# Byte-wide local node numbers for the transposed one-hot, broadcast to all partitions two blocks per DMA

A Trainium2 kernel in raw Bass, reviewed for correctness before it was run.

## The reference

~~~python
import numpy as np
import jax
import jax.numpy as jnp
def _softmax(x, axis=-1):
    return jax.nn.softmax(x, axis=axis)
def _gelu(x):
    return jax.nn.gelu(x, approximate=True)
def _silu(x):
    return jax.nn.silu(x)
def _sigmoid(x):
    return jax.nn.sigmoid(x)
def _layernorm(x, axis=-1, eps=1e-05):
    m = jnp.mean(x, axis=axis, keepdims=True)
    v = jnp.var(x, axis=axis, keepdims=True)
    return (x - m) / jnp.sqrt(v + eps)
def _scatter_add(tgt, idx, src, axis=0):
    return tgt.at[idx].add(src)
def _segment_sum(src, seg, n):
    return jax.ops.segment_sum(src, seg, n)
kernel_name = 'mk_gnn_preln_d2_gnn_r8_1e4cef'
def setup_inputs(seed: int=0):
    np.random.seed(seed)
    _w = jnp.asarray
    def _rec_inputs():
        import jax
        import jax.numpy as jnp
        _gk = jax.random.key(seed)
        x = -8.776e-05 + 1 * jax.random.normal(jax.random.fold_in(_gk, 1), (12500, 256), jnp.float32)
        _s = jax.random.randint(jax.random.fold_in(_gk, 2), (100000,), 0, 12500, jnp.int32)
        _d = jax.random.randint(jax.random.fold_in(_gk, 3), (100000,), 0, 12500, jnp.int32)
        _loop = jnp.arange(12500, dtype=jnp.int32)
        src = jnp.concatenate([_s, _d, _loop])
        dst = jnp.concatenate([_d, _s, _loop])
        _o = jnp.argsort(dst, stable=True)
        src = src[_o]
        dst = dst[_o]
        edge_type_16 = jax.random.randint(jax.random.fold_in(_gk, 12), (212500,), 0, 16, jnp.int32)
        edge_weight1 = jax.random.uniform(jax.random.fold_in(_gk, 13), (212500, 1), jnp.float32, 0.0, 1)
        return (x, src, dst, edge_type_16, edge_weight1)
    x, src, dst, edge_type_16, edge_weight1 = _rec_inputs()
    def _L0_gnn_setup():
        import jax, jax.numpy as jnp
        import numpy as np
        N = 2500
        E = 40000
        HID = 256
        HEADS = 8
        HD = HID // HEADS
        key = jax.random.key(seed)
        ks = jax.random.split(key, 12)
        scale = 1.0 / np.sqrt(HID).astype(np.float32)
        def lin_w(k):
            return jax.random.normal(k, (HID, HID), jnp.float32) * scale
        def lin_b(k):
            return jax.random.normal(k, (HID,), jnp.float32) * 0.01
        return {'h': jax.random.normal(ks[0], (N, HID), jnp.float32), 'Wq': lin_w(ks[1]), 'bq': lin_b(ks[2]), 'Wk': lin_w(ks[3]), 'bk': lin_b(ks[4]), 'Wv': lin_w(ks[5]), 'bv': lin_b(ks[6]), 'Wo': lin_w(ks[7]), 'bo': lin_b(ks[8]), 'rows': jax.random.randint(ks[9], (E,), 0, N), 'cols': jax.random.randint(ks[10], (E,), 0, N)}
    _L0_gnn_all = _L0_gnn_setup()
    _L0_gnn_in = {k: v for k, v in _L0_gnn_all.items() if k in ('Wq', 'bq', 'Wk', 'bk', 'Wv', 'bv', 'Wo', 'bo')}
    del _L0_gnn_all
    def _L1_gnn_setup():
        import jax, jax.numpy as jnp
        import numpy as np
        N_NODES = 6250
        N_EDGES = 100000
        NUM_RELS = 16
        FEAT = 256
        OUT = 256
        key = jax.random.key(seed)
        ks = jax.random.split(key, 7)
        h = jax.random.normal(ks[0], (N_NODES, FEAT), dtype=jnp.float32)
        norm = jax.random.uniform(ks[1], (N_EDGES, 1), dtype=jnp.float32)
        weight = jax.random.normal(ks[2], (NUM_RELS, FEAT, OUT), dtype=jnp.float32) * 0.05
        gate_weight = jax.random.normal(ks[3], (NUM_RELS, FEAT, 1), dtype=jnp.float32) * 0.05
        src = jax.random.randint(ks[4], (N_EDGES,), 0, N_NODES)
        dst = jax.random.randint(ks[5], (N_EDGES,), 0, N_NODES)
        rel_type = jax.random.randint(ks[6], (N_EDGES,), 0, NUM_RELS)
        return {'h': h, 'norm': norm, 'weight': weight, 'gate_weight': gate_weight, 'src': src, 'dst': dst, 'rel_type': rel_type}
    _L1_gnn_all = _L1_gnn_setup()
    _L1_gnn_in = {k: v for k, v in _L1_gnn_all.items() if k in ('weight', 'gate_weight')}
    del _L1_gnn_all
    return {'x': x, 'src': src, 'dst': dst, 'edge_type_16': edge_type_16, 'edge_weight1': edge_weight1, 'L0_gnn_Wq': _L0_gnn_in['Wq'], 'L0_gnn_bq': _L0_gnn_in['bq'], 'L0_gnn_Wk': _L0_gnn_in['Wk'], 'L0_gnn_bk': _L0_gnn_in['bk'], 'L0_gnn_Wv': _L0_gnn_in['Wv'], 'L0_gnn_bv': _L0_gnn_in['bv'], 'L0_gnn_Wo': _L0_gnn_in['Wo'], 'L0_gnn_bo': _L0_gnn_in['bo'], 'L1_gnn_weight': _L1_gnn_in['weight'], 'L1_gnn_gate_weight': _L1_gnn_in['gate_weight']}
def reference(x, src, dst, edge_type_16, edge_weight1, L0_gnn_Wq, L0_gnn_bq, L0_gnn_Wk, L0_gnn_bk, L0_gnn_Wv, L0_gnn_bv, L0_gnn_Wo, L0_gnn_bo, L1_gnn_weight, L1_gnn_gate_weight):
    import jax
    import jax.numpy as jnp
    def _L0_gnn_ref(h, Wq, bq, Wk, bk, Wv, bv, Wo, bo, rows, cols):
        import jax, jax.numpy as jnp
        import numpy as np
        N = 2500
        E = 40000
        HID = 256
        HEADS = 8
        HD = HID // HEADS
        n = h.shape[0]
        scaling = HD ** (-0.5)
        q = (h @ Wq + bq).reshape(n, HD, HEADS) * scaling
        k = (h @ Wk + bk).reshape(n, HD, HEADS)
        v = (h @ Wv + bv).reshape(n, HD, HEADS)
        s = jnp.einsum('edh,edh->eh', q[rows], k[cols])
        m = jax.ops.segment_max(s, rows, num_segments=n)
        e = jnp.exp(s - m[rows])
        z = jax.ops.segment_sum(e, rows, num_segments=n)
        attn = e / z[rows]
        out = jax.ops.segment_sum(attn[:, None, :] * v[cols], rows, num_segments=n)
        return out.reshape(n, -1) @ Wo + bo
    def _L1_gnn_ref(h, norm, weight, gate_weight, src, dst, rel_type):
        import jax, jax.numpy as jnp
        import numpy as np
        N_NODES = 6250
        N_EDGES = 100000
        NUM_RELS = 16
        FEAT = 256
        OUT = 256
        n_nodes = h.shape[0]
        all_msg = jnp.einsum('nf,rfo->rno', h, weight)
        msg = all_msg[rel_type, src] * norm
        all_gate = jnp.einsum('nf,rf->rn', h, gate_weight[..., 0])
        gate = jax.nn.sigmoid(all_gate[rel_type, src])[:, None]
        msg = msg * gate
        agg = jax.ops.segment_sum(msg, dst, num_segments=n_nodes)
        return jax.nn.relu(agg)
    h = jnp.maximum(_layernorm(x, axis=-1), 0.0)
    x = x + _L0_gnn_ref(h, L0_gnn_Wq, L0_gnn_bq, L0_gnn_Wk, L0_gnn_bk, L0_gnn_Wv, L0_gnn_bv, L0_gnn_Wo, L0_gnn_bo, src, dst)
    h = jnp.maximum(_layernorm(x, axis=-1), 0.0)
    x = x + _L1_gnn_ref(h, edge_weight1, L1_gnn_weight, L1_gnn_gate_weight, src, dst, edge_type_16)
    return x
_drawn_inputs = setup_inputs
def setup_inputs(seed=0):
    import zlib
    import numpy as np
    out = dict(_drawn_inputs(seed))
    spreads = {}
    factors = {'L0_gnn_bq': 64.0, 'L0_gnn_bk': 64.0, 'L0_gnn_bv': 5.826, 'L0_gnn_bo': 6.444}
    for name, (base, spread) in spreads.items():
        noise = np.random.default_rng([zlib.crc32(name.encode()), seed]).standard_normal(out[name].shape)
        drawn = base * np.exp(spread * noise) if base else spread * noise
        out[name] = jnp.asarray(drawn.astype(out[name].dtype))
    for name, factor in factors.items():
        out[name] = (out[name] * factor).astype(out[name].dtype)
    return out
~~~

## The kernel before

This version passed the check below.

Parts that the change does not touch are left out, as marked.

~~~python
import concourse.bass as bass
from concourse import mybir
from contextlib import ExitStack
F32 = mybir.dt.float32
F32R = mybir.dt.float32r
BF16 = mybir.dt.bfloat16
I32 = mybir.dt.int32
ALU = mybir.AluOpType
ACT = mybir.ActivationFunctionType
AX = mybir.AxisListType
P = 128
D = 256
C = D // P
H = 8
HD = D // H
R = 16
N = 12500
E = 212500
B = 14
PAIRS = B // 2
RING = 3
BLOCKS = -(-E // (P * B))
FULL = E // (P * B)
TAIL = E - FULL * P * B
TAIL_P, TAIL_B = TAIL // B, TAIL % B
TILES = -(-N // P)
COLUMNS = BLOCKS * B
PAD_NODE = 16384
ROW = 2 * D + H
AGG = D + H
EPS = 1e-5
NEG = -3e38
TINY = 1e-30
QG = [4, 4, 4, 2]
HALVES = (range(0, 8), range(8, 14))
GROUP_STEPS = 11
WEIGH_STEPS = 14
ANY_SEMS = ("any_ready", "any_filled", "any_kv_in", "any_q_in", "any_max_in", "any_acc_in", "any_max_out",
            "any_written", "any_grouped", "any_weighed", "any_put", "any_exps_got", "any_msg_in", "any_total_in",
            "any_total_out", "any_grouped_c", "any_added")
def row0(i):
    return N - P if isinstance(i, int) and i == TILES - 1 else i * P
def heads_apart(ap):
    return ap.rearrange("p (g h d) -> p g h d", h=H, d=HD)
def heads_inside(ap):
    return ap.rearrange("p (g d h) -> p g h d", h=H, d=HD)
def wait(eng, sem, value):
    if not isinstance(value, int) or value > 0:
        eng.wait_ge(sem, value)
def step(j, u, by=0):
    k = u + by
    return RING * (j + k // RING) + k % RING, k % RING, j + k // RING
def rounds(eng, body, count, unroll):
    for i in range(count):
        body(i // unroll, i % unroll)
def build(nc, x, src, dst, etype, eweight, wq, bq, wk, bk, wv, bv, wo, bo, wrel, wgate, out):
    def dram(name, shape, dt):
        return nc.dram_tensor(name, shape, dt, kind="Internal").ap()
    q_rows = dram("q_rows", [N + P, 2 * D], F32)
    local_rows = dram("local_rows", [BLOCKS, P * B], BF16)
    kv_rows = dram("kv_rows", [N, 2 * D], F32)
    agg_rows = dram("agg_rows", [N + P, AGG], F32)
    x1_rows = dram("x1_rows", [N, D], F32)
    msg_rows = dram("msg_rows", [N * R, D], F32)
    run_flags = dram("run_flags", [BLOCKS, 2 * P], F32)
    max_rows = dram("max_rows", [N + P, H], F32)
    acc_rows = dram("acc_rows", [N + P, D], F32)
    with ExitStack() as whole:
        def keep(name, shape, dt):
            return whole.enter_context(nc.sbuf_tensor(name, shape, dt))
        any_sems = {name: whole.enter_context(nc.semaphore(name)) for name in ANY_SEMS}
        ident = keep("ident", [P, P], F32)
        iota_row = keep("iota_row", [P, P], F32)
        iota_col = keep("iota_col", [P, 1], F32)
        eps = keep("eps", [P, 1], F32)
        src_idx = keep("src_idx", [P, BLOCKS, B], I32)
        msg_idx = keep("msg_idx", [P, BLOCKS, B], I32)
        weight = keep("weight", [P, BLOCKS, B], F32)
# ... lines 79 to 87 left out
        carry_row = keep("carry_row", [P, BLOCKS], F32)
        project(nc, x, src, dst, etype, eweight, wq, bq, wk, bk, wv, bv, q_rows, kv_rows, run_flags, local_rows, ident,
                iota_row, iota_col, eps, src_idx, msg_idx, weight, local, new_run, not_first, not_last, base,
                low_base, low_shift, is_last, carry_row, irregular)
        attend(nc, q_rows, kv_rows, run_flags, local_rows, agg_rows, ident, iota_row, iota_col, src_idx, local, new_run,
               not_first, not_last, base, is_last, carry_row)
        attend_any(nc, any_sems, q_rows, kv_rows, agg_rows, max_rows, irregular, ident, iota_row, iota_col, src_idx, local, base)
# ... lines 95 to 98 left out
def project(nc, x, src, dst, etype, eweight, wq, bq, wk, bk, wv, bv, q_rows, kv_rows, run_flags, local_rows, ident,
            iota_row, iota_col, eps, src_idx, msg_idx, weight, local, new_run, not_first, not_last, base, low_base, low_shift,
            is_last, carry_row, irregular):
    with ExitStack() as ctx:
        def sb(name, shape, dt=F32):
            return ctx.enter_context(nc.sbuf_tensor(name, shape, dt))
        def ps(name, shape, dt=F32):
            return ctx.enter_context(nc.psum_tensor(name, shape, dt))
        def sem(name):
            return ctx.enter_context(nc.semaphore(name))
# ... lines 109 to 111 left out
        b_q_in = sb("b_q_in", [P, D])
        b_k_in = sb("b_k_in", [P, D])
        b_q = sb("b_q", [P, D])
        b_kv = sb("b_kv", [P, 2 * D])
        xt = sb("xt", [P, 2, D])
        stats = sb("stats", [P, 2, 6])
        mv = sb("mv", [P, 2, 2])
        std = sb("std", [P, 2])
        rstd = sb("rstd", [P, 2])
        shift = sb("shift", [P, 2])
        ht = sb("ht", [P, 2, D])
        h_hi = sb("hp_hi", [P, 2, C, P], F32R)
        h_lo = sb("hp_lo", [P, 2, C, P], F32R)
        kv = sb("kv", [P, 2, 2 * D])
        qf = sb("qf", [P, 2, D])
        q2 = sb("q2", [P, 2, 2 * D], F32R)
        dst_rows = sb("dst_rows", [BLOCKS, P * B], I32)
        first_row = sb("first_row", [BLOCKS, 1])
        local_row = sb("local_row", [BLOCKS, P * B], BF16)
        dst_i = sb("dst_i", [P, BLOCKS, B], I32)
        type_i = sb("type_i", [P, BLOCKS, B], I32)
        dst_f = sb("dst_f", [P, BLOCKS, B])
        lasts = sb("lasts", [P, BLOCKS])
        before = sb("before", [P, BLOCKS])
        flags = sb("flags", [P, BLOCKS, 2])
        sel = sb("sel", [P, 2, P])
        ends = sb("ends", [P, 2, BLOCKS])
        first_f = sb("first_f", [P, BLOCKS])
        low_first = sb("low_first", [P, BLOCKS])
        tmp = sb("tmp", [P, BLOCKS])
        tmp2 = sb("tmp2", [P, BLOCKS])
        zeros = sb("zeros", [P, 2 * D])
        all_ones = sb("all_ones", [P, P])
        steps = sb("steps", [P, BLOCKS, B])
        faults = sb("faults", [P, BLOCKS, B])
        fault = sb("fault", [P, 2])
        fault_max = sb("fault_max", [P, 1])
# ... lines 149 to 164 left out
        hi_got, lo_got = sem("hi_got"), sem("lo_got")
        rows_set, rows_in, first_got, rows_got, rows_out = (sem("rows_set"), sem("rows_in"), sem("first_row_got"),
                                                            sem("local_row_got"), sem("rows_out"))
        kv_out = [sem(f"kv_out{i}") for i in range(2)]
        q_out = [sem(f"q_out{i}") for i in range(2)]
# ... lines 170 to 175 left out
        def _(sp):
            for c in range(C):
                sp.dma_start(w_all[:, c, 0:D], wq[c * P:(c + 1) * P, :]).then_inc(weights_in, 16)
                sp.dma_start(w_all[:, c, D:2 * D], wk[c * P:(c + 1) * P, :]).then_inc(weights_in, 16)
                sp.dma_start(w_all[:, c, 2 * D:3 * D], wv[c * P:(c + 1) * P, :]).then_inc(weights_in, 16)
            sp.dma_start(b_q_in[:, :], bq.partition_broadcast(P)).then_inc(weights_in, 16)
            sp.dma_start(b_k_in[:, :], bk.partition_broadcast(P)).then_inc(weights_in, 16)
            sp.dma_start(b_kv[:, D:2 * D], bv.partition_broadcast(P)).then_inc(weights_in, 16)
            def load_x(j, u):
                i = 2 * j + u
                wait(sp, h_got, i - 1)
                sp.nop(nofuse=True)
                sp.dma_start(xt[:, u, :], x[bass.ds(row0(i), P), :]).then_inc(x_in[u], 16)
            for i in range(4):
                load_x(i // 2, i % 2)
            sp.wait_ge(zeros_set, 1)
            sp.dma_start(q_rows[N:N + P, :], zeros[:, :]).then_inc(zeros_out, 16)
            sp.wait_ge(rows_set, 1)
            sp.dma_start(dst_rows[0:FULL, :], dst[0:FULL * P * B].rearrange("(s e) -> s e", e=P * B)
                         ).then_inc(rows_in, 16)
            sp.dma_start(dst_rows[FULL:BLOCKS, 0:TAIL], dst[FULL * P * B:E].rearrange("(s e) -> s e", s=1)
                         ).then_inc(rows_in, 16)
            for i in range(4, TILES):
                load_x(i // 2, i % 2)
                if i == 12:
                    sp.wait_ge(rows_got, 1)
                    sp.dma_start(local_rows[:, :], local_row[:, :]).then_inc(rows_out, 16)
            sp.wait_ge(zeros_out, 16)
            sp.wait_ge(rows_out, 16)
        @block.gpsimd
        def _(pool):
            pool.iota(iota_row[:, :], [[1, P]], base=0, channel_multiplier=0,
                      allow_small_or_imprecise_dtypes=True).then_inc(consts, 1)
            pool.iota(iota_col[:, :], [[0, 1]], base=0, channel_multiplier=1,
                      allow_small_or_imprecise_dtypes=True).then_inc(consts, 1)
            def store(j, u):
                i = 2 * j + u
                if isinstance(i, int) and i == TILES - 1:
                    pool.wait_ge(kv_out[1 - u], 16 * (TILES // 2))
                    pool.wait_ge(q_out[1 - u], 16 * (TILES // 2))
                wait(pool, kv_got, i + 1)
                pool.dma_start(kv_rows[bass.ds(row0(i), P), :], kv[:, u, :]).then_inc(kv_out[u], 16)
                wait(pool, lo_got, i + 1)
                pool.dma_start(q_rows[row0(i):row0(i) + P, :], q2[:, u, :].bitcast(F32)).then_inc(q_out[u], 16)
            rounds(pool, store, TILES, 2)
# ... lines 221 to 230 left out
        def _(act):
# ... lines 232 to 240 left out
            def normalise(i, u):
                act.wait_ge(mv_got, i + 1)
                nc.scalar.activation(std[:, u:u + 1], mv[:, u, 1:2], ACT.Sqrt, bias=eps[:, 0:1],
                                     scale=1.0).then_inc(std_got, 1)
                act.wait_ge(shift_got, i + 1)
                wait(act, hT_put, i - 1)
                nc.scalar.activation(ht[:, u, :], xt[:, u, :], ACT.Relu, bias=shift[:, u:u + 1],
                                     scale=rstd[:, u:u + 1]).then_inc(h_got, 1)
            def high_part(i, u):
# ... lines 250 to 305 left out
        def _(dve):
            nc.vector.memset(eps[:, :], EPS).then_inc(consts, 1)
            nc.vector.memset(zeros[:, :], 0.0).then_inc(zeros_set, 1)
            nc.vector.memset(dst_rows[:, :], PAD_NODE).then_inc(rows_set, 1)
            nc.vector.memset(dst_i[:, :, :], PAD_NODE).then_inc(lists_set, 1)
            nc.vector.memset(src_idx[:, :, :], 0).then_inc(lists_set, 1)
# ... lines 312 to 334 left out
            def low_part(i, u):
                dve.wait_ge(h_hi_got, i + 1)
                wait(dve, mm_done, i - 1)
                nc.vector.tensor_tensor(h_lo[:, u, :, :], hT_ps[u][:, :, :], h_hi[:, u, :, :].bitcast(F32),
                                        ALU.subtract).then_inc(h_lo_got, 1)
            dve.wait_ge(w_hi_got, 2 * C)
            for c in range(C):
                nc.vector.tensor_tensor(heads_apart(w_lo[:, c, 0:2 * D]), heads_inside(w_all[:, c, 0:2 * D]),
                                        heads_apart(w_hi[:, c, 0:2 * D].bitcast(F32)), ALU.subtract).then_inc(w_lo_got, 1)
                nc.vector.tensor_tensor(w_lo[:, c, 2 * D:3 * D], w_all[:, c, 2 * D:3 * D],
                                        w_hi[:, c, 2 * D:3 * D].bitcast(F32), ALU.subtract).then_inc(w_lo_got, 1)
            moments(0, 0, 0)
            affine(0, 0)
# ... lines 348 to 350 left out
            def body(j, u):
# ... lines 352 to 358 left out
                                               ALU.add).then_inc(q_got, 1)
                if two_more:
                    affine(i + 2, u)
                if not (isinstance(i, int) and i == TILES - 1):
                    low_part(i + 1, 1 - u)
                dve.wait_ge(mm_done, i + 1)
                if not isinstance(j, int) or j > 0:
                    dve.wait_ge(kv_out[u], 16 * j)
                nc.vector.tensor_tensor(kv[:, u, :], kv_ps[u][:, :], b_kv[:, :], ALU.add).then_inc(kv_got, 1)
                dve.wait_ge(hi_got, i + 1)
                nc.vector.tensor_tensor(q2[:, u, D:2 * D], qf[:, u, :], q2[:, u, 0:D].bitcast(F32),
                                        ALU.subtract).then_inc(lo_got, 1)
                if i == 8:
                    dve.wait_ge(rows_in, 32)
                    nc.vector.tensor_scalar(first_row[:, :], dst_rows[:, 0:1], float(N), None, ALU.min
                                            ).then_inc(first_got, 1)
                    dve.wait_ge(first_got, 1)
                    nc.vector.tensor_scalar(local_row[:, :].rearrange("s (t p) -> s p t", t=B),
                                            dst_rows[:, :].rearrange("s (p t) -> s p t", t=B), first_row[:, 0:1], None,
                                            ALU.subtract).then_inc(rows_got, 1)
            rounds(dve, body, TILES, 2)
            done = [0]
            def then(ins):
                done[0] += 1
                ins.then_inc(laid, 1)
            dve.wait_ge(lists_in, 16 * 4 * (3 if TAIL_B else 2))
            then(nc.vector.tensor_copy(dst_f[:, :, :], dst_i[:, :, :]))
            then(nc.vector.tensor_scalar(sel[:, 0, :], iota_col[:, 0:1].broadcast_to([P, P]), 0.0, None,
                                         ALU.is_equal))
            then(nc.vector.tensor_scalar(sel[:, 1, :], iota_col[:, 0:1].broadcast_to([P, P]), float(P - 1), None,
                                         ALU.is_equal))
            dve.wait_ge(laid, done[0])
            nc.vector.memset(before[0:1, 0:1], -1.0)
            nc.vector.tensor_copy(lasts[:, :], dst_f[:, :, B - 1]).then_inc(lasts_got, 1)
            then(nc.vector.scalar_tensor_tensor(msg_idx[:, :, :], src_idx[:, :, :], float(R), type_i[:, :, :],
                                                ALU.mult, ALU.add))
            first = dst_f[:, :, 0:1].broadcast_to([P, BLOCKS, B])
            final = dst_f[:, :, B - 1:B].broadcast_to([P, BLOCKS, B])
            then(nc.vector.tensor_tensor(new_run[:, :, 1:B], dst_f[:, :, 1:B], dst_f[:, :, 0:B - 1], ALU.not_equal))
            then(nc.vector.memset(new_run[:, :, 0:1], 1.0))
# ... lines 399 to 403 left out
            for mask in (new_run, not_first, not_last):
                then(nc.vector.tensor_scalar(mask[:, :, :], mask[:, :, :], NEG, None, ALU.mult))
            then(nc.vector.tensor_scalar(first_f[:, :], ends[:, 0, :], float(N), None, ALU.min))
            then(nc.vector.tensor_scalar(low_first[:, :], ends[:, 0, :], float(N - P), None, ALU.min))
            dve.wait_ge(laid, done[0])
            then(nc.vector.tensor_copy(base[:, :], first_f[:, :]))
            then(nc.vector.tensor_copy(low_base[:, :], low_first[:, :]))
            wide = [P, BLOCKS, B]
            then(nc.vector.tensor_tensor(local[:, :, :], dst_f[:, :, :], first_f[:, :].unsqueeze(2).broadcast_to(wide),
                                         ALU.subtract))
            then(nc.vector.tensor_tensor(tmp[:, :], ends[:, 1, :], first_f[:, :], ALU.subtract))
            then(nc.vector.tensor_tensor(carry_row[:, 1:BLOCKS], ends[:, 1, 0:BLOCKS - 1], first_f[:, 1:BLOCKS],
                                         ALU.subtract))
            then(nc.vector.memset(carry_row[:, 0:1], -1.0))
            then(nc.vector.tensor_tensor(tmp2[:, 1:BLOCKS], low_first[:, 0:BLOCKS - 1], low_first[:, 1:BLOCKS],
                                         ALU.subtract))
            then(nc.vector.memset(tmp2[:, 0:1], 0.0))
            dve.wait_ge(laid, done[0])
# ... lines 422 to 427 left out
            nc.vector.tensor_scalar(flags[:, :, :], flags[:, :, :], NEG, None, ALU.mult).then_inc(flags_got, 1)
            then(nc.vector.tensor_scalar(dst_f[:, :, :], dst_f[:, :, :], float(N), None, ALU.min))
            then(nc.vector.tensor_scalar(before[:, :], before[:, :], float(N), None, ALU.min))
            then(nc.vector.memset(all_ones[:, :], 1.0))
            dve.wait_ge(laid, done[0])
            then(nc.vector.tensor_tensor(steps[:, :, 1:B], dst_f[:, :, 1:B], dst_f[:, :, 0:B - 1], ALU.subtract))
            then(nc.vector.tensor_tensor(steps[:, :, 0], dst_f[:, :, 0], before[:, :], ALU.subtract))
            then(nc.vector.scalar_tensor_tensor(tmp[:, :], dst_f[:, :, B - 1], float(N - 1), first_f[:, :],
                                                ALU.min, ALU.subtract))
            dve.wait_ge(laid, done[0])
            then(nc.vector.scalar_tensor_tensor(faults[:, :, :], steps[:, :, :], 1.0, steps[:, :, :], ALU.subtract,
                                                ALU.mult))
            then(nc.vector.tensor_scalar(tmp2[:, :], tmp[:, :], float(P - 1), None, ALU.is_gt))
            dve.wait_ge(laid, done[0])
            nc.vector.tensor_reduce(fault[:, 0:1], faults[:, :, :], AX.XY, ALU.max).then_inc(fault_got, 1)
            nc.vector.tensor_reduce(fault[:, 1:2], tmp2[:, :], AX.X, ALU.max).then_inc(fault_got, 1)
            dve.wait_ge(ends_put, 2)
            nc.vector.tensor_reduce(fault_max[:, :], fault_ps[:, :], AX.X, ALU.max).then_inc(fault_got, 1)
            dve.wait_ge(fault_got, 3)
            nc.vector.tensor_scalar(irregular[:, :], fault_max[:, :], 0.5, None, ALU.is_gt)
def attend(nc, q_rows, kv_rows, run_flags, local_rows, agg_rows, ident, iota_row, iota_col, src_idx, local, new_run,
           not_first, not_last, base, is_last, carry_row):
    with ExitStack() as ctx:
        def sb(name, shape, dt=F32):
            return ctx.enter_context(nc.sbuf_tensor(name, shape, dt))
        def ps(name, shape, dt=F32):
            return ctx.enter_context(nc.psum_tensor(name, shape, dt))
        def sem(name):
            return ctx.enter_context(nc.semaphore(name))
        kv = [sb(f"kvg{u}", [P, B, ROW]) for u in range(RING)]
        q_win = [sb(f"q_win{u}", [P, 2 * D]) for u in range(2)]
        onehot = [sb(f"onehot{u}", [P, B, P]) for u in range(2)]
        local_wide = [sb(f"local_wide{u}", [P, P * B], BF16) for u in range(2)]
        onehotT = [sb(f"onehotT{u}", [P, B, P], F32R) for u in range(2)]
        one = sb("one", [P, 1])
        minus_row = sb("minus_row", [P, 1])
        score = sb("score", [P, H, B])
        starts = [sb(f"starts{u}", [P, H * B + 1]) for u in range(2)]
        run_fwd = sb("run_fwd", [P, H * B])
        run_max = sb("run_max", [P, H * B])
        list_flags = [sb(f"list_flags{u}", [H, 2 * P + 1]) for u in range(2)]
        list_fwd = sb("list_fwd", [H, 2, 2 * P])
        list_max = sb("list_max", [H, P, 2])
        seg_first = sb("seg_first", [P, H, B])
        seg_last = sb("seg_last", [P, H, B])
        seg_two = sb("seg_two", [P, H, B])
        seg_all = sb("seg_all", [P, H, B])
        arg = sb("arg", [P, H, B])
        drop = sb("drop", [H, 1])
        fade = sb("fade", [1, H])
        sums = [sb(f"sums{u}", [P, AGG]) for u in range(RING)]
# ... lines 479 to 490 left out
        flags_in = [sem(f"flags_in{u}") for u in range(2)]
        wide_in = [sem(f"wide_in{u}") for u in range(2)]
        agg_out = [sem(f"agg_out{u}") for u in range(RING)]
        tables_set = sem("tables_set")
        wide_got, oT_got, qe_put, prod_got = sem("wide_got"), sem("oT_got"), sem("qe_put"), sem("prod_got")
        dist_got, hot_got, starts_got = sem("dist_got"), sem("hot_got"), sem("starts_got")
        score_got, fwd_got, run_got = sem("score_got"), sem("fwd_got"), sem("run_got")
# ... lines 498 to 500 left out
        exp_got, fade_got, ev_got = sem("exp_got"), sem("fade_got"), sem("ev_got")
        agg_done, sums_got = sem("agg_done"), sem("sums_got")
        carry_put, carried_got = sem("carry_put"), sem("carried_got")
        block = ctx.enter_context(nc.Block())
        LAST = BLOCKS - 1
        TABLES = 7
        @block.sync
        def _(sp):
            firsts = {}
            def store(i):
                u = i % RING
                sp.wait_ge(sums_got, i + 1)
                if i > 0:
                    sp.wait_ge(agg_out[(i - 1) % RING], 16 * ((i - 1) // RING + 1))
                sp.nop(nofuse=True)
                sp.dma_start(agg_rows[bass.ds(firsts.pop(i), P), :], sums[u][:, :]).then_inc(agg_out[u], 16)
            def loads(i):
                v = i % 2
                wait(sp, oT_got, i - 1)
                sp.nop(nofuse=True)
                sp.dma_start(local_wide[v][:, :], local_rows[i:i + 1, :].broadcast_to([P, P * B])
                             ).then_inc(wide_in[v], 16)
                wait(sp, qe_put, len(QG) * (i - 1))
                sp.nop(nofuse=True)
                firsts[i] = sp.value_load(base[0:1, i:i + 1], min_val=0, max_val=N)
                sp.dma_start(q_win[v][:, :], q_rows[bass.ds(firsts[i], P), :]).then_inc(q_in[v], 16)
                wait(sp, lmax_got, i - 1)
                sp.nop(nofuse=True)
                sp.dma_start(list_flags[v][:, 0:2 * P],
                             run_flags[i:i + 1, :].broadcast_to([H, 2 * P])).then_inc(flags_in[v], 16)
            sp.wait_ge(tables_set, TABLES)
            for i in range(BLOCKS):
                loads(i)
                if i >= RING:
                    store(i - RING)
            for i in range(BLOCKS - RING, BLOCKS):
                store(i)
            for u in range(RING):
                sp.wait_ge(agg_out[u], 16 * len(range(u, BLOCKS, RING)))
        @block.gpsimd
# ... lines 541 to 552 left out
        def _(dve):
# ... lines 554 to 557 left out
            nc.vector.memset(list_fwd[:, :, :], 0.0).then_inc(tables_set, 1)
            nc.vector.tensor_scalar(minus_row[:, :], iota_col[:, :], -1.0, None, ALU.mult).then_inc(tables_set, 1)
            dve.wait_ge(tables_set, TABLES)
            def product(i, g):
# ... lines 562 to 582 left out
            def borders(i):
# ... lines 584 to 593 left out
                nc.vector.tensor_scalar(drop[:, :], list_fwd[:, 1 - v, 2 * P - 1:2 * P],
                                        list_max[:, 0, 0:1], 0.0, ALU.subtract, ALU.min).then_inc(drop_got, 1)
            def exponents(i):
                wide = [P, H, B]
                dve.wait_ge(back_put, i + 1)
                nc.vector.tensor_tensor(seg_first[:, :, :], back_ps[:, 0, :].unsqueeze(2).broadcast_to(wide),
                                        not_first[:, i:i + 1, :].broadcast_to(wide), ALU.add).then_inc(segs_got, 1)
                nc.vector.tensor_tensor(seg_last[:, :, :], back_ps[:, 1, :].unsqueeze(2).broadcast_to(wide),
                                        not_last[:, i:i + 1, :].broadcast_to(wide), ALU.add).then_inc(segs_got, 1)
                dve.wait_ge(segs_got, 2 * (i + 1))
                nc.vector.tensor_tensor(seg_two[:, :, :], seg_first[:, :, :], seg_last[:, :, :],
# ... lines 605 to 609 left out
                nc.vector.tensor_tensor(arg[:, :, :], score[:, :, :], seg_all[:, :, :],
                                        ALU.subtract).then_inc(arg_got, 1)
            def weigh(i):
                u = i % RING
                dve.wait_ge(exp_got, i + 1)
                for part in HALVES:
                    rows = slice(part[0], part[-1] + 1)
                    v = kv[u][:, rows, D:2 * D].rearrange("p t (d h) -> p t d h", h=H)
                    e = e_ps[:, :, rows].rearrange("p h t -> p t h").unsqueeze(2).broadcast_to([P, len(part), HD, H])
                    nc.vector.tensor_tensor(v, v, e, ALU.mult).then_inc(ev_got, 1)
            def carry(i):
# ... lines 621 to 624 left out
                nc.vector.tensor_tensor(
                    carried[:, :].rearrange("o (d h) -> o d h", h=H), carry_ps[:, :].rearrange("o (d h) -> o d h", h=H),
                    fade[:, :].unsqueeze(1).broadcast_to([1, AGG // H, H]), ALU.mult).then_inc(carried_got, 1)
            for i in range(BLOCKS + 1):
                if i < BLOCKS:
                    product(i, 0)
                if i > 0:
                    borders(i - 1)
                if i < BLOCKS:
                    product(i, 1)
                if i > 0:
                    exponents(i - 1)
                if i < BLOCKS:
                    product(i, 2)
                    product(i, 3)
                if i > 0:
                    weigh(i - 1)
                if i > 1:
                    carry(i - 1)
                if i < BLOCKS:
                    run_maxima(i)
        @block.scalar
        def _(act):
            def turned(i):
                v = i % 2
                act.wait_ge(wide_in[v], 16 * (i // 2 + 1))
                nc.scalar.activation(local_wide[v][:, :], local_wide[v][:, :], ACT.Abs, bias=minus_row[:, 0:1],
                                     scale=1.0).then_inc(wide_got, 1)
                act.wait_ge(wide_got, i + 1)
                wait(act, qe_put, len(QG) * (i - 1))
                nc.scalar.activation(onehotT[v][:, :, :], local_wide[v][:, :].rearrange("n (t p) -> n t p", t=B), ACT.Relu,
                                     bias=one[:, 0:1], scale=-1.0).then_inc(oT_got, 1)
            def exponentials(i):
                act.wait_ge(arg_got, i + 1)
                nc.scalar.activation(fade[:, :], drop_ps, ACT.Exp).then_inc(fade_got, 1)
                nc.scalar.activation(kv[i % RING][:, :, 2 * D:ROW].rearrange("p t h -> p h t"), arg[:, :, :],
                                     ACT.Exp)
                nc.scalar.activation(e_ps, arg[:, :, :], ACT.Exp).then_inc(exp_got, 1)
            def one_hots(i):
                v = i % 2
                for t in range(B):
                    last = nc.scalar.activation(onehot[v][:, t, :], iota_row[:, :], ACT.Abs,
                                                bias=local[:, i, t:t + 1], scale=-1.0)
                last.then_inc(dist_got, 1)
                act.wait_ge(dist_got, i + 1)
                nc.scalar.activation(onehot[v][:, :, :], onehot[v][:, :, :], ACT.Relu, bias=one[:, 0:1],
                                     scale=-1.0).then_inc(hot_got, 1)
            def run_starts(i):
                nc.scalar.copy(starts[i % 2][:, 0:H * B].rearrange("p (h t) -> p h t", h=H),
                               new_run[:, i:i + 1, :].broadcast_to([P, H, B])).then_inc(starts_got, 1)
            def take_sums(i):
                u = i % RING
# ... lines 677 to 694 left out
        def _(pe):
            def expand_q(i, g):
                v = i % 2
                if g == 0:
                    pe.wait_ge(q_in[v], 16 * (i // 2 + 1))
                    pe.wait_ge(oT_got, i + 1)
                if g != 1 or i == 1:
                    wait(pe, prod_got, len(QG) * i + g - 1)
# ... lines 703 to 757 left out
def messages(nc, x, agg_rows, wo, bo, wrel, wgate, x1_rows, msg_rows, ident, eps):
    with ExitStack() as ctx:
        def sb(name, shape, dt=F32):
            return ctx.enter_context(nc.sbuf_tensor(name, shape, dt))
        def ps(name, shape, dt=F32):
            return ctx.enter_context(nc.psum_tensor(name, shape, dt))
        def sem(name):
            return ctx.enter_context(nc.semaphore(name))
# ... lines 766 to 809 left out
        G = R // 2
# ... lines 811 to 814 left out
        def _(pool):
            pool.dma_start(w_o[:, :, :], wo.rearrange("(c p) d -> p c d", p=P)).then_inc(weights_in, 16)
            pool.dma_start(b_o[:, :], bo.partition_broadcast(P)).then_inc(weights_in, 16)
            pool.dma_start(gate_w[:, :, :], wgate.rearrange("(c p) r -> p c r", p=P)).then_inc(weights_in, 16)
            def load(j, u):
# ... lines 820 to 849 left out
        def _(dve):
            def attention(i, j, u):
# ... lines 852 to 857 left out
                nc.vector.tensor_tensor(
                    att[:, :].rearrange("p (d h) -> p d h", h=H), agg[:, u, 0:D].rearrange("p (d h) -> p d h", h=H),
                    inv[:, u, :].unsqueeze(1).broadcast_to([P, HD, H]), ALU.mult).then_inc(att_got, 1)
                wait(dve, x1_got, i)
                nc.vector.tensor_tensor(xb[:, :], xt[:, u, :], b_o[:, :], ALU.add).then_inc(xb_got, 1)
# ... lines 863 to 881 left out
            def low_part(i, u):
                dve.wait_ge(hi_got, i + 1)
                wait(dve, big_put, G * (i - 1))
                nc.vector.tensor_tensor(h_lo[:, u, :, :], hT_ps[:, :, :], h_hi[:, u, :, :].bitcast(F32),
                                        ALU.subtract).then_inc(lo_got, 1)
            def scaled(i, u, g):
                wait(dve, big_put, G * i + g + 1)
# ... lines 889 to 913 left out
            for c in range(C):
                dve.wait_ge(w_hi_got, c + 1)
                nc.vector.tensor_tensor(w_lo[:, c, :, :], msg[:, c, :, :], w_hi[:, c, :, :].bitcast(F32),
                                        ALU.subtract).then_inc(w_lo_got, 1)
            dve.wait_ge(w_hi_got, C + 1)
            nc.vector.tensor_tensor(gate_lo[:, :, :], gate_w[:, :, :], gate_hi[:, :, :].bitcast(F32),
                                    ALU.subtract).then_inc(w_lo_got, 1)
            dve.wait_ge(w_lo_got, C + 1)
            residual(0, 0, 0)
# ... lines 923 to 926 left out
        def _(act):
# ... lines 928 to 931 left out
            def hidden(i, u):
                act.wait_ge(mv_got, i + 1)
                nc.scalar.activation(std[:, :], mv[:, 1:2], ACT.Sqrt, bias=eps[:, 0:1], scale=1.0).then_inc(std_got, 1)
                act.wait_ge(shift_got, i + 1)
                wait(act, hT_put, i)
# ... lines 937 to 1038 left out
def collect(nc, msg_rows, x1_rows, iota_row, msg_idx, weight, local, base, low_base, low_shift, out):
    with ExitStack() as ctx:
        def sb(name, shape, dt=F32):
            return ctx.enter_context(nc.sbuf_tensor(name, shape, dt))
        def sem(name):
            return ctx.enter_context(nc.semaphore(name))
# ... lines 1045 to 1052 left out
        sum_ps = [ctx.enter_context(nc.psum_tensor(f"sum_ps_c{u}", [P, D], F32)) for u in range(RING)]
# ... lines 1054 to 1097 left out
        def _(dve):
# ... lines 1099 to 1107 left out
            def body(j, u):
# ... lines 1109 to 1115 left out
                if not (isinstance(i, int) and i == 0):
# ... lines 1117 to 1119 left out
                    finish(ip, jp, up)
            nc.vector.tensor_tensor(below[:, :], base[:, :], low_base[:, :], ALU.subtract).then_inc(below_got, 1)
            dve.wait_ge(below_got, 1)
            nc.vector.tensor_tensor(low_local[:, :, :], local[:, :, :],
# ... lines 1124 to 1163 left out
def group_setup(nc, g, local, base, iota_row, iota_col, ready):
    nc.vector.tensor_tensor(g["dst_all"].rearrange("p (s b) -> p s b", b=B), local[:, :, :],
                            base[:, :].unsqueeze(2).broadcast_to([P, BLOCKS, B]), ALU.add).then_inc(ready, 1)
    nc.vector.memset(g["ones"][:, :], 1.0).then_inc(ready, 1)
    nc.vector.tensor_scalar(g["before"][:, :], iota_row[:, :], iota_col[:, 0:1], None, ALU.is_lt).then_inc(ready, 1)
    nc.vector.tensor_scalar(g["spare"][:, :], iota_col[:, 0:1], float(N), None, ALU.add).then_inc(ready, 1)
def group_column(nc, dve, k, g, grouped, written, put, put_before, puts, idx, ident, spread_ps):
# ... lines 1171 to 1191 left out
    nc.vector.scalar_tensor_tensor(g["offset"][:, :], g["node"][:, :], g["spare"][:, 0:1], g["leads"][:, :],
                                   ALU.subtract, ALU.mult).then_inc(grouped, 1)
    dve.wait_ge(grouped, GROUP_STEPS * k + 9)
    nc.vector.tensor_tensor(g["slot"][:, :], g["offset"][:, :], g["spare"][:, :], ALU.add).then_inc(grouped, 1)
# ... lines 1196 to 1209 left out
def attend_any(nc, sems, q_rows, kv_rows, agg_rows, max_rows, irregular, ident, iota_row, iota_col, src_idx, local, base):
    with ExitStack() as ctx:
        def sb(name, shape, dt=F32):
            return ctx.enter_context(nc.sbuf_tensor(name, shape, dt))
# ... lines 1214 to 1233 left out
        spread_ps = ctx.enter_context(nc.psum_tensor("spread_ps_a", [P, P], F32))
        scores_ps = ctx.enter_context(nc.psum_tensor("scores_ps_a", [P, H, P], F32))
        sum_ps = ctx.enter_context(nc.psum_tensor("sum_ps_a", [P, AGG], F32))
# ... lines 1237 to 1353 left out
def collect_any(nc, sems, msg_rows, x1_rows, acc_rows, irregular, ident, iota_row, iota_col, msg_idx, weight, local, base,
                out):
    with ExitStack() as ctx:
        def sb(name, shape, dt=F32):
            return ctx.enter_context(nc.sbuf_tensor(name, shape, dt))
# ... lines 1359 to 1367 left out
        spread_ps = ctx.enter_context(nc.psum_tensor("spread_ps_c", [P, P], F32))
        sum_ps = ctx.enter_context(nc.psum_tensor("sum_ps_any", [P, D], F32))
# ... lines 1370 to 1446 left out
def kernel(**inputs):
# ... lines 1448 to 1456 left out
    args = [nc.dram_tensor("in_" + name, arrays[name].shape, mybir.dt.from_np(arrays[name].dtype),
                           kind="ExternalInput").ap() for name in names]
    out = nc.dram_tensor("out_rows", [N, D], F32, kind="ExternalOutput").ap()
# ... lines 1460 to 1463 left out
~~~

## The change

The per-edge local node numbers that feed the transposed one-hot in `attend` are stored as one byte each, clamped at `FAR = 255.0`, instead of as bf16. One broadcast DMA then fetches two blocks into a `[P, 2, P * B]` byte buffer, which halves both the bytes and the number of these loads. ScalarE writes the absolute distance into a separate bf16 tile, `distance`, and builds `onehotT` from it. A loaded buffer can therefore be refilled once its two distances have been taken.

~~~diff
--- before.py
+++ after.py
@@ -4,8 +4,9 @@
 F32 = mybir.dt.float32
 F32R = mybir.dt.float32r
 BF16 = mybir.dt.bfloat16
 I32 = mybir.dt.int32
+U8 = mybir.dt.uint8
 ALU = mybir.AluOpType
 ACT = mybir.ActivationFunctionType
 AX = mybir.AxisListType
 P = 128
@@ -28,8 +29,9 @@
 PAD_NODE = 16384
 ROW = 2 * D + H
 AGG = D + H
 EPS = 1e-5
+FAR = 255.0
 NEG = -3e38
 TINY = 1e-30
 QG = [4, 4, 4, 2]
 HALVES = (range(0, 8), range(8, 14))
@@ -56,9 +58,9 @@
 def build(nc, x, src, dst, etype, eweight, wq, bq, wk, bk, wv, bv, wo, bo, wrel, wgate, out):
     def dram(name, shape, dt):
         return nc.dram_tensor(name, shape, dt, kind="Internal").ap()
     q_rows = dram("q_rows", [N + P, 2 * D], F32)
-    local_rows = dram("local_rows", [BLOCKS, P * B], BF16)
+    local_rows = dram("local_rows", [BLOCKS + BLOCKS % 2, P * B], U8)
     kv_rows = dram("kv_rows", [N, 2 * D], F32)
     agg_rows = dram("agg_rows", [N + P, AGG], F32)
     x1_rows = dram("x1_rows", [N, D], F32)
     msg_rows = dram("msg_rows", [N * R, D], F32)
@@ -126,9 +128,9 @@
         qf = sb("qf", [P, 2, D])
         q2 = sb("q2", [P, 2, 2 * D], F32R)
         dst_rows = sb("dst_rows", [BLOCKS, P * B], I32)
         first_row = sb("first_row", [BLOCKS, 1])
-        local_row = sb("local_row", [BLOCKS, P * B], BF16)
+        local_row = sb("local_row", [BLOCKS, P * B], U8)
         dst_i = sb("dst_i", [P, BLOCKS, B], I32)
         type_i = sb("type_i", [P, BLOCKS, B], I32)
         dst_f = sb("dst_f", [P, BLOCKS, B])
         lasts = sb("lasts", [P, BLOCKS])
@@ -198,9 +200,9 @@
             for i in range(4, TILES):
                 load_x(i // 2, i % 2)
                 if i == 12:
                     sp.wait_ge(rows_got, 1)
-                    sp.dma_start(local_rows[:, :], local_row[:, :]).then_inc(rows_out, 16)
+                    sp.dma_start(local_rows[0:BLOCKS, :], local_row[:, :]).then_inc(rows_out, 16)
             sp.wait_ge(zeros_out, 16)
             sp.wait_ge(rows_out, 16)
         @block.gpsimd
         def _(pool):
@@ -373,10 +375,10 @@
                     nc.vector.tensor_scalar(first_row[:, :], dst_rows[:, 0:1], float(N), None, ALU.min
                                             ).then_inc(first_got, 1)
                     dve.wait_ge(first_got, 1)
                     nc.vector.tensor_scalar(local_row[:, :].rearrange("s (t p) -> s p t", t=B),
-                                            dst_rows[:, :].rearrange("s (p t) -> s p t", t=B), first_row[:, 0:1], None,
-                                            ALU.subtract).then_inc(rows_got, 1)
+                                            dst_rows[:, :].rearrange("s (p t) -> s p t", t=B), first_row[:, 0:1], FAR,
+                                            ALU.subtract, ALU.min).then_inc(rows_got, 1)
             rounds(dve, body, TILES, 2)
             done = [0]
             def then(ins):
                 done[0] += 1
@@ -456,9 +458,10 @@
             return ctx.enter_context(nc.semaphore(name))
         kv = [sb(f"kvg{u}", [P, B, ROW]) for u in range(RING)]
         q_win = [sb(f"q_win{u}", [P, 2 * D]) for u in range(2)]
         onehot = [sb(f"onehot{u}", [P, B, P]) for u in range(2)]
-        local_wide = [sb(f"local_wide{u}", [P, P * B], BF16) for u in range(2)]
+        local_wide = [sb(f"local_wide{u}", [P, 2, P * B], U8) for u in range(2)]
+        distance = sb("distance", [P, P * B], BF16)
         onehotT = [sb(f"onehotT{u}", [P, B, P], F32R) for u in range(2)]
         one = sb("one", [P, 1])
         minus_row = sb("minus_row", [P, 1])
         score = sb("score", [P, H, B])
@@ -515,12 +518,14 @@
                 sp.nop(nofuse=True)
                 sp.dma_start(agg_rows[bass.ds(firsts.pop(i), P), :], sums[u][:, :]).then_inc(agg_out[u], 16)
             def loads(i):
                 v = i % 2
-                wait(sp, oT_got, i - 1)
-                sp.nop(nofuse=True)
-                sp.dma_start(local_wide[v][:, :], local_rows[i:i + 1, :].broadcast_to([P, P * B])
-                             ).then_inc(wide_in[v], 16)
+                if i % 2 == 0:
+                    w = i // 2 % 2
+                    wait(sp, wide_got, i - 2)
+                    sp.nop(nofuse=True)
+                    two = local_rows[i:i + 2, :].rearrange("s e -> (s e)").partition_broadcast(P)
+                    sp.dma_start(local_wide[w][:, :, :].rearrange("n s e -> n (s e)"), two).then_inc(wide_in[w], 16)
                 wait(sp, qe_put, len(QG) * (i - 1))
                 sp.nop(nofuse=True)
                 firsts[i] = sp.value_load(base[0:1, i:i + 1], min_val=0, max_val=N)
                 sp.dma_start(q_win[v][:, :], q_rows[bass.ds(firsts[i], P), :]).then_inc(q_in[v], 16)
@@ -646,14 +651,16 @@
         @block.scalar
         def _(act):
             def turned(i):
                 v = i % 2
-                act.wait_ge(wide_in[v], 16 * (i // 2 + 1))
-                nc.scalar.activation(local_wide[v][:, :], local_wide[v][:, :], ACT.Abs, bias=minus_row[:, 0:1],
+                w = i // 2 % 2
+                act.wait_ge(wide_in[w], 16 * (i // 4 + 1))
+                wait(act, oT_got, i)
+                nc.scalar.activation(distance[:, :], local_wide[w][:, i % 2, :], ACT.Abs, bias=minus_row[:, 0:1],
                                      scale=1.0).then_inc(wide_got, 1)
                 act.wait_ge(wide_got, i + 1)
                 wait(act, qe_put, len(QG) * (i - 1))
-                nc.scalar.activation(onehotT[v][:, :, :], local_wide[v][:, :].rearrange("n (t p) -> n t p", t=B), ACT.Relu,
+                nc.scalar.activation(onehotT[v][:, :, :], distance[:, :].rearrange("n (t p) -> n t p", t=B), ACT.Relu,
                                      bias=one[:, 0:1], scale=-1.0).then_inc(oT_got, 1)
             def exponentials(i):
                 act.wait_ge(arg_got, i + 1)
                 nc.scalar.activation(fade[:, :], drop_ps, ACT.Exp).then_inc(fade_got, 1)
~~~

## The check

The check is the build for the chip, then a run in the instruction-level simulator with its race detector on. The run must end, and the outputs must be finite and agree with the reference within bounds. The ways it can end:

A. it passes
B. a data race: two accesses to the same memory (SBUF, PSUM or DRAM) that nothing orders, a PSUM bank conflict among them
C. a semaphore race: a wait that different increments can meet, or an increment or clear that is not ordered with a wait and can change what the wait sees
D. deadlock or hang: instructions wait on each other for ever, whether the build finds the cycle, the simulator stops, or the run times out
E. NaN or inf turns up in an output or on the way
F. wrong values: finite, but they differ from the reference by more than the check allows
G. a read of memory that was never written or still holds another tile's data, or an access out of bounds
H. the build refuses the kernel: no space, an operand or instruction that the hardware rules do not allow, or a check of the builder such as low-precision accumulation
I. the chip stops the program with an error

## The review, before the run

Sizes first. `P * B` is 1792, so `BLOCKS` is 119, `FULL` is 118 and `TAIL` is 1044. `local_rows` now has 120 rows of bytes, and the pair loads run at i = 0, 2, ..., 118, which is 60 DMAs.

**`local_wide` refill (SP DMA against ScalarE reads).** Pair k = i/2 goes to slot `w = i // 2 % 2`. The slot's previous tenant is pair k-2, that is blocks i-4 and i-3. `wait(sp, wide_got, i - 2)` requires the Abs of blocks 0 to i-3 to be complete, which is exactly enough. At i = 0 and i = 2 there is no previous tenant and the wait is skipped. Only the Abs reads this buffer now, so `wide_got` is the right semaphore in place of `oT_got`.

**`wide_in[w]` counts.** Block i waits for `16 * (i // 4 + 1)`. Blocks 0 and 1 need the first DMA on slot 0, 2 and 3 the first on slot 1, and 4 and 5 the second on slot 0. Block 118 lies in pair 59 on slot 1, the thirtieth DMA there. It waits for 16 * 30 = 480, which matches. The next DMA on a slot cannot start until both readers have passed, so two DMAs never share one semaphore in flight.

**`distance`, a single buffer.** Abs of block i writes it after `wait(act, oT_got, i)`, so the Relu of block i-1 has finished reading. The Relu reads it after `act.wait_ge(wide_got, i + 1)`. Both same-engine hazards carry a semaphore. `onehotT[v]` keeps its `qe_put` wait.

**The wait removed from SP.** `oT_got` no longer gates `loads`. The `q_win` load keeps its own `qe_put` wait, `list_flags` keeps `lmax_got`, and stores keep `sums_got`. Nothing else visible depended on the old wait.

**Deadlock.** SP's direct waits on ScalarE at block i need only its block i-3. ScalarE's block i needs a load issued at i or i-1. The self-wait on `oT_got` is met by an instruction earlier in the same queue. No cycle appears.

**Values.** The operation is `ALU.subtract, ALU.min` with a pointer scalar and the immediate 255. The `drop` computation already uses that operand form. `dst` is sorted, so differences are never negative. Padding of 16384 minus about 12440 clamps to 255. For rows 0 to 127 its distance is at least 128, so Relu(1 - d) is zero. Distances reach at most 255, and bf16 holds those integers exactly. A block spanning more than 128 nodes is marked irregular, as before.

**Layouts and dtypes.** `rearrange("s e -> (s e)")` merges two contiguous DRAM rows. `partition_broadcast(P)` on a 1-D view is used for the biases already. Source and destination are both [128, 3584] bytes, so the HWDGE queue performs no cast. ScalarE reads uint8 and writes bf16 in SBUF, where the PSUM write-width rule does not apply.

**DRAM order.** `local_rows[0:BLOCKS, :]` is written once, and SP waits for `rows_out` before `project` ends.

**Space.** The two `local_wide` buffers stay at 7168 bytes per partition, and `distance` adds 3584. The visible `attend` tensors total about 144 KB and the kept ones about 50 KB. Against roughly 208 KiB usable (the Trainium skill, "SBUF — State Buffer"), this fits unless the omitted lines are large.

**Least trusted place.** Row 119 of `local_rows` is never written, yet the load at i = 118 reads rows 118 and 119. Its bytes land in `local_wide[1][:, 1, :]`, which would be read only by block 119, and there is none. The bytes are uint8, so a NaN fill has no floating-point meaning in this copy. A failure would need the simulator to refuse a plain copy of unwritten DRAM bytes. Filling unwritten memory with NaN suggests that it detects misuse by value instead.

Chances: A 84%, B 2%, C 1%, D 1%, E 1%, F 2%, G 6%, H 3%, I 0%.

Forecast: A

## The result

The version read memory that it had not written, or went out of bounds.

~~~text
RuntimeError: Attempt to read data for DRAM tensor local_rows accessed memory that's partially uninitialized
~~~

## The repair

A later version passed the same check. Against the failing version:

~~~diff
--- before.py
+++ after.py
@@ -53,19 +53,19 @@
     k = u + by
     return RING * (j + k // RING) + k % RING, k % RING, j + k // RING
 def rounds(eng, body, count, unroll):
     for i in range(count):
         body(i // unroll, i % unroll)
 def build(nc, x, src, dst, etype, eweight, wq, bq, wk, bk, wv, bv, wo, bo, wrel, wgate, out):
     def dram(name, shape, dt):
         return nc.dram_tensor(name, shape, dt, kind="Internal").ap()
     q_rows = dram("q_rows", [N + P, 2 * D], F32)
-    local_rows = dram("local_rows", [BLOCKS + BLOCKS % 2, P * B], U8)
+    local_rows = dram("local_rows", [BLOCKS, P * B], U8)
     kv_rows = dram("kv_rows", [N, 2 * D], F32)
     agg_rows = dram("agg_rows", [N + P, AGG], F32)
     x1_rows = dram("x1_rows", [N, D], F32)
     msg_rows = dram("msg_rows", [N * R, D], F32)
     run_flags = dram("run_flags", [BLOCKS, 2 * P], F32)
     max_rows = dram("max_rows", [N + P, H], F32)
     acc_rows = dram("acc_rows", [N + P, D], F32)
     with ExitStack() as whole:
         def keep(name, shape, dt):
@@ -517,20 +517,22 @@
                     sp.wait_ge(agg_out[(i - 1) % RING], 16 * ((i - 1) // RING + 1))
                 sp.nop(nofuse=True)
                 sp.dma_start(agg_rows[bass.ds(firsts.pop(i), P), :], sums[u][:, :]).then_inc(agg_out[u], 16)
             def loads(i):
                 v = i % 2
                 if i % 2 == 0:
                     w = i // 2 % 2
                     wait(sp, wide_got, i - 2)
                     sp.nop(nofuse=True)
-                    two = local_rows[i:i + 2, :].rearrange("s e -> (s e)").partition_broadcast(P)
-                    sp.dma_start(local_wide[w][:, :, :].rearrange("n s e -> n (s e)"), two).then_inc(wide_in[w], 16)
+                    n = min(2, BLOCKS - i)
+                    sp.dma_start(local_wide[w][:, 0:n, :].rearrange("n s e -> n (s e)"),
+                                 local_rows[i:i + n, :].rearrange("s e -> (s e)").partition_broadcast(P)
+                                 ).then_inc(wide_in[w], 16)
                 wait(sp, qe_put, len(QG) * (i - 1))
                 sp.nop(nofuse=True)
                 firsts[i] = sp.value_load(base[0:1, i:i + 1], min_val=0, max_val=N)
                 sp.dma_start(q_win[v][:, :], q_rows[bass.ds(firsts[i], P), :]).then_inc(q_in[v], 16)
                 wait(sp, lmax_got, i - 1)
                 sp.nop(nofuse=True)
                 sp.dma_start(list_flags[v][:, 0:2 * P],
                              run_flags[i:i + 1, :].broadcast_to([H, 2 * P])).then_inc(flags_in[v], 16)
             sp.wait_ge(tables_set, TABLES)
~~~

## Which parts matter

Each of these was run through the same check:

- only the part of the repair at lines 62 to 62 (from `local_rows = dram("local_rows", [BLOCKS + BLOCKS % 2, P * B], U8)`) of the failing version: was refused by the build ("IndexError: slice (Some(118), Some(120), None) for dimension 0 is out of range [0, 119] for [119, 1792] /   line 94, in build: attend(nc, q_rows, kv_rows, run_flags, local_rows, agg_rows, ident, iota_row, iota_col, src_idx, local, new_run, /   line 510, in attend: @block.sync")
- only the part of the repair at lines 526 to 527 (from `two = local_rows[i:i + 2, :].rearrange("s e -> (s e)").partition_broad`) of the failing version: passed the check

## Why

**The cause.** Three lines disagree about how many rows of `local_rows` exist.

- The declaration `local_rows = dram("local_rows", [BLOCKS + BLOCKS % 2, P * B], U8)` gives it an even number of rows.
- The only visible store is `sp.dma_start(local_rows[0:BLOCKS, :], local_row[:, :])`.
- The load takes two rows at a time: `two = local_rows[i:i + 2, :].rearrange("s e -> (s e)").partition_broadcast(P)`.

**The arithmetic.** `P * B` is 1792. `E // (P * B)` is 212500 // 1792 = 118 with 1044 edges over, so `BLOCKS` is 119 and the tensor has 120 rows. The store fills rows 0 to 118. The load runs under `if i % 2 == 0:` for i = 0, 2, ..., 118, and the last trip reads rows 118 and 119.

Row 118 is written and row 119 is written by nothing shown. That is half of the bytes the DMA reads, which fits the words "partially uninitialized" for `local_rows`. The padding row kept the slice inside the tensor, but nothing gave it contents.

**The repair.** The part that matters replaces the load with `n = min(2, BLOCKS - i)`, `local_wide[w][:, 0:n, :]` and `local_rows[i:i + n, :]`. At i = 118, n is 1, so only row 118 is read and only the first half of the slot is written. Run alone, this part passed the check with the 120-row declaration still in place.

The other part shrinks the tensor to `[BLOCKS, P * B]`. Run alone, it was refused by the build, because slice 118 to 120 does not fit in `[119, 1792]`. It is not needed for the pass; it removes a row that has no use. The refusal also confirms which slice runs past the last written row.

This is a cure, since the unwritten row is no longer read at all. The second half of slot 1 keeps the bytes of block 115 after the last load. Block 118 reads `local_wide[w][:, i % 2, :]` with i % 2 = 0, so it does not touch them. The semaphore counts are unchanged, because the shorter DMA still adds 16 to `wide_in[w]`.

The byte dtype, the `FAR` clamp, the `distance` tile and the `wide_got` wait stay as they were, so they have nothing to do with the failure.

**Not settled.** The message names the tensor, not the instruction or the trip. The code and the runs of parts supply those. Writing row 119 once before the pair loads would probably also satisfy the check, but that was not run.

## On a chip

Probably only the checker objects: row 119 lies inside the declared tensor, and its bytes would land in `local_wide[1][:, 1, :]`, which no existing block reads after the last load. This rests on the kernel's code; no run on a chip is shown.

## The review in hindsight

The review found the exact place. It wrote that "Row 119 of `local_rows` is never written, yet the load at i = 118 reads rows 118 and 119" and named it the least trusted, then gave A 84% and G only 6%.

The step that went wrong was the last one: "Filling unwritten memory with NaN suggests that it detects misuse by value instead." That was a guess about how the simulator notices unwritten bytes. It was made for a dtype that, as the review itself observed, cannot hold a NaN. It moved the question from whether unwritten bytes are read to whether they are ever used. The check asked the first question: a plain DMA read of unwritten DRAM was enough.

Three lines gave the answer: 120 rows declared, `local_rows[0:BLOCKS, :]` stored, `i:i + 2` loaded at i = 118. The kernel visibly gives contents to some of its other padding. `sp.dma_start(q_rows[N:N + P, :], zeros[:, :])` fills the extra rows of `q_rows`, and `dst_rows` is set to `PAD_NODE` before its loads. The new padding row had no such line, which should have weighed towards G.

The sizes, semaphore counts and hazard reasoning on the new buffers are consistent with the repaired version passing.

## What to carry to other kernels

When loads are grouped in twos or more, divide the real trip count by the group and look at the last group. If a tensor was padded to make that slice legal, find the line that writes the padding, or shorten the last load. In this check a DMA that only copies unwritten DRAM bytes already counts as a read, even if no later instruction uses them and the dtype has no NaN.
